# Draining the last two node groups: sharing the final normalisation between ScalarE and VectorE and splitting the last store

A Trainium2 kernel in raw Bass, reviewed for correctness before it was run.

## The reference

~~~python
import numpy as np
import jax
import jax.numpy as jnp
def _softmax(x, axis=-1):
    return jax.nn.softmax(x, axis=axis)
def _gelu(x):
    return jax.nn.gelu(x, approximate=True)
def _silu(x):
    return jax.nn.silu(x)
def _sigmoid(x):
    return jax.nn.sigmoid(x)
def _layernorm(x, axis=-1, eps=1e-05):
    m = jnp.mean(x, axis=axis, keepdims=True)
    v = jnp.var(x, axis=axis, keepdims=True)
    return (x - m) / jnp.sqrt(v + eps)
def _scatter_add(tgt, idx, src, axis=0):
    return tgt.at[idx].add(src)
def _segment_sum(src, seg, n):
    return jax.ops.segment_sum(src, seg, n)
kernel_name = 'mk_gnn_resnorm_d1_gnn_r64_b44a84'
def setup_inputs(seed: int=0):
    np.random.seed(seed)
    _w = jnp.asarray
    def _rec_inputs():
        import jax
        import jax.numpy as jnp
        _gk = jax.random.key(seed)
        x = -0.000202 + 1 * jax.random.normal(jax.random.fold_in(_gk, 1), (100000, 128), jnp.float32)
        src = jax.random.randint(jax.random.fold_in(_gk, 2), (25000,), 0, 100000, jnp.int32)
        dst = jax.random.randint(jax.random.fold_in(_gk, 3), (25000,), 0, 100000, jnp.int32)
        _o = jnp.argsort(dst, stable=True)
        src = src[_o]
        dst = dst[_o]
        return (x, src, dst)
    x, src, dst = _rec_inputs()
    def _L0_gnn_setup():
        import jax, jax.numpy as jnp
        import numpy as np
        N_NODES = 50000
        N_EDGES = 12500
        HID = 128
        key = jax.random.key(seed)
        ks = jax.random.split(key, 10)
        d = HID
        s1 = 1.0 / np.sqrt(2 * d)
        s2 = 1.0 / np.sqrt(d)
        return {'node_features': jax.random.normal(ks[0], (N_NODES, d), dtype=jnp.float32), 'edge_indices': jax.random.randint(ks[1], (N_EDGES, 2), 0, N_NODES, dtype=jnp.int64), 'msg_w1': jax.random.uniform(ks[2], (2 * d, d), jnp.float32, -s1, s1), 'msg_b1': jax.random.uniform(ks[3], (d,), jnp.float32, -s1, s1), 'msg_w2': jax.random.uniform(ks[4], (d, d), jnp.float32, -s2, s2), 'msg_b2': jax.random.uniform(ks[5], (d,), jnp.float32, -s2, s2), 'upd_w1': jax.random.uniform(ks[6], (2 * d, d), jnp.float32, -s1, s1), 'upd_b1': jax.random.uniform(ks[7], (d,), jnp.float32, -s1, s1), 'upd_w2': jax.random.uniform(ks[8], (d, d), jnp.float32, -s2, s2), 'upd_b2': jax.random.uniform(ks[9], (d,), jnp.float32, -s2, s2)}
    _L0_gnn_all = _L0_gnn_setup()
    _L0_gnn_in = {k: v for k, v in _L0_gnn_all.items() if k in ('msg_w1', 'msg_b1', 'msg_w2', 'msg_b2', 'upd_w1', 'upd_b1', 'upd_w2', 'upd_b2')}
    del _L0_gnn_all
    return {'x': x, 'src': src, 'dst': dst, 'L0_gnn_msg_w1': _L0_gnn_in['msg_w1'], 'L0_gnn_msg_b1': _L0_gnn_in['msg_b1'], 'L0_gnn_msg_w2': _L0_gnn_in['msg_w2'], 'L0_gnn_msg_b2': _L0_gnn_in['msg_b2'], 'L0_gnn_upd_w1': _L0_gnn_in['upd_w1'], 'L0_gnn_upd_b1': _L0_gnn_in['upd_b1'], 'L0_gnn_upd_w2': _L0_gnn_in['upd_w2'], 'L0_gnn_upd_b2': _L0_gnn_in['upd_b2']}
def reference(x, src, dst, L0_gnn_msg_w1, L0_gnn_msg_b1, L0_gnn_msg_w2, L0_gnn_msg_b2, L0_gnn_upd_w1, L0_gnn_upd_b1, L0_gnn_upd_w2, L0_gnn_upd_b2):
    import jax
    import jax.numpy as jnp
    def _L0_gnn_ref(node_features, edge_indices, msg_w1, msg_b1, msg_w2, msg_b2, upd_w1, upd_b1, upd_w2, upd_b2):
        import jax, jax.numpy as jnp
        import numpy as np
        N_NODES = 50000
        N_EDGES = 12500
        HID = 128
        src = edge_indices[:, 0]
        dst = edge_indices[:, 1]
        edge_input = jnp.concatenate([node_features[src], node_features[dst]], axis=-1)
        h = jax.nn.relu(edge_input @ msg_w1 + msg_b1)
        message = h @ msg_w2 + msg_b2
        messages = jax.ops.segment_sum(message, dst, num_segments=node_features.shape[0])
        update_input = jnp.concatenate([node_features, messages], axis=-1)
        u = jax.nn.relu(update_input @ upd_w1 + upd_b1)
        return u @ upd_w2 + upd_b2
    edge_index_t = jnp.stack([src, dst], axis=1)
    x = _layernorm(x + _L0_gnn_ref(x, edge_index_t, L0_gnn_msg_w1, L0_gnn_msg_b1, L0_gnn_msg_w2, L0_gnn_msg_b2, L0_gnn_upd_w1, L0_gnn_upd_b1, L0_gnn_upd_w2, L0_gnn_upd_b2), axis=-1)
    return x
_drawn_inputs = setup_inputs
def setup_inputs(seed=0):
    import zlib
    import numpy as np
    out = dict(_drawn_inputs(seed))
    spreads = {}
    factors = {'L0_gnn_msg_w1': 3.481,
     'L0_gnn_msg_b1': 8.0,
     'L0_gnn_msg_w2': 2.77,
     'L0_gnn_msg_b2': 8.0,
     'L0_gnn_upd_b1': 3.846}
    for name, (base, spread) in spreads.items():
        noise = np.random.default_rng([zlib.crc32(name.encode()), seed]).standard_normal(out[name].shape)
        drawn = base * np.exp(spread * noise) if base else spread * noise
        out[name] = jnp.asarray(drawn.astype(out[name].dtype))
    for name, factor in factors.items():
        out[name] = (out[name] * factor).astype(out[name].dtype)
    return out
~~~

## The kernel before

This version passed the check below.

Parts that the change does not touch are left out, as marked.

~~~python
from contextlib import ExitStack
import numpy as np
import concourse.bass as bass
from concourse import mybir
ALU = mybir.AluOpType
ACT = mybir.ActivationFunctionType
F32 = mybir.dt.float32
F32R = mybir.dt.float32r
BF16 = mybir.dt.bfloat16
I32 = mybir.dt.int32
P = 128
QUAD = 4
W = QUAD * P
ROWS = 16
NODES = P * ROWS
EDGES = W
NQ = ROWS // QUAD
RING = 4
PEEL = 5
EPS = 1e-5
TURNS = {0: 0, 1: 1, 2: 2, "src": 3, "dst": 4, 3: 5}
N_TURNS = len(TURNS)
LOWS = {0: 0, 1: 1, 2: 2, "src": 3, "dst": 4, 3: 5}
N_LOWS = len(LOWS)
OUTS = {0: 0, 1: 1, 2: 2, 3: 3, "edge": 4}
N_OUTS = len(OUTS)
BLOCKS = ROWS + QUAD
ACT_RUNS = [range(0, 4), range(4, 6), range(6, 10), range(10, 14)]
ACT_NORM = ACT_RUNS[-1].stop
DVE_RUNS = [range(14, 17), range(17, 19), range(19, 20)]
def gnn_resnorm(nc, x, src, dst, msg_w1, msg_b1, msg_w2, msg_b2, upd_w1, upd_b1, upd_w2, upd_b2, out):
    N, D = x.shape
    E = src.shape[0]
    GROUPS = -(-N // NODES)
    SHORT = GROUPS * NODES - N
    E_PAD = GROUPS * EDGES
    assert D == P and E_PAD >= E and (GROUPS - PEEL) % RING == 0 and SHORT % ROWS == 0
    LOOPS = (GROUPS - PEEL) // RING
    COLS = E_PAD // P
    CHECKS = max(d for d in range(1, P + 1) if (E - 1) % d == 0)
    PART = E_PAD // 16
    FIRST_CHECK = 2 * NODES - SHORT
    FAR = 1 << 20
    CHECKED = GROUPS - 2
    SPLIT = 10
    assert E % SPLIT == 0 and N < FAR
    src_pad = nc.dram_tensor("src_pad", [E_PAD], I32).ap()
    dst_pad = nc.dram_tensor("dst_pad", [E_PAD + 2], I32).ap()
    goes_on = nc.dram_tensor("goes_on", [E_PAD], BF16).ap()
    pairs = nc.dram_tensor("pairs", [E_PAD, 2], I32).ap()
    kept_rows = nc.dram_tensor("kept_rows", [GROUPS * P, QUAD * P], F32).ap()
    kept_index = nc.dram_tensor("kept_index", [GROUPS * P, QUAD], I32).ap()
    with ExitStack() as ctx:
        def sb(name, shape, dt=F32):
            return ctx.enter_context(nc.sbuf_tensor(name, shape, dt))
        def sem(name):
            return ctx.enter_context(nc.semaphore(name))
        def sems(name):
            return [sem(f"{name}{q}") for q in range(RING)]
        turned_ps = ctx.enter_context(nc.psum_tensor("turned_ps", [P, 2, W], F32))
        pre_ps = ctx.enter_context(nc.psum_tensor("pre_ps", [P, 2, W], F32))
        out_ps = ctx.enter_context(nc.psum_tensor("out_ps", [P, 2, W], F32))
        edge_ps = ctx.enter_context(nc.psum_tensor("edge_ps", [P, 2, W], F32))
        w_msg1, w_upd1 = sb("w_msg1", [P, 2, P]), sb("w_upd1", [P, 2, P])
        w_m = w_upd1[:, 1, :]
        HIGH, LOW = 0, 1
        msg1_parts, upd1_parts = (sb(n, [P, 2, 2, P], F32R) for n in ("msg1_parts", "upd1_parts"))
        src_parts, dst_parts, x_parts = (
            [t[:, part, half, :] for part in (HIGH, LOW)]
            for t, half in ((msg1_parts, 0), (msg1_parts, 1), (upd1_parts, 0)))
        w_msg2, w_msg2T, w_fold, w_out, ident = (
# ... lines 72 to 119 left out
        upd1_in, b_u_in, b_row_in, w_out_in, fold_in, message_weights_in, before_in = (
            sem(n) for n in ("upd1_in", "b_u_in", "b_row_in", "w_out_in", "fold_in", "message_weights_in", "before_in"))
        checks_in = sem("checks_in")
        waits_passed = sem("waits_passed")
        ident_made, pads_made, edges_ready = (sem(n) for n in ("ident_made", "pads_made", "edges_ready"))
        consts_made, split_made, rest_made, parts_in = (
            sem(n) for n in ("consts_made", "split_made", "rest_made", "parts_in"))
        set_pe, set_act = sem("set_pe"), sem("set_act")
        x_in, z_stored = sems("x_in"), sems("z_stored")
        src_i_in, dst_i_in, same_in = sems("src_i_in"), sems("dst_i_in"), sems("same_in")
        all_in, falls_made, falls_max, falls_added, unsorted_made = (
            sem(n) for n in ("all_in", "falls_made", "falls_max", "falls_added", "unsorted_made"))
        numbers_made, part_in, part_ready, compared, counted, places_made, placed = (
            sem(n) for n in ("numbers_made", "part_in", "part_ready", "compared", "counted", "places_made", "placed"))
        dst_f_made, number_moved, pair_loaded, col_made, apart, rewritten = (
            sem(n) for n in ("dst_f_made", "number_moved", "pair_loaded", "col_made", "apart", "rewritten"))
        in_order, all_same_made, goes_on_out = (sem(n) for n in ("in_order", "all_same_made", "goes_on_out"))
        checks_made, last_dst_in, far_made, any_far_made = (
            sem(n) for n in ("checks_made", "last_dst_in", "far_made", "any_far_made"))
        src_gathered, dst_gathered, scattered = sems("src_gathered"), sems("dst_gathered"), sems("scattered")
        turned, turn_copied = sem("turned"), sem("turn_copied")
        low_made, weights_high, weights_low = sem("low_made"), sem("weights_high"), sem("weights_low")
        pre_done, u_done = sem("pre_done"), sem("u_done")
        out_done, z_done, stats_done = sem("out_done"), sem("z_done"), sem("stats_done")
        h_pre, h_done, m_pre, m_done = (sem(n) for n in ("h_pre", "h_done", "m_pre", "m_done"))
        sum_done, edge_pre_ps, edge_pre_done, edge_u_done = (
            sem(n) for n in ("sum_done", "edge_pre_ps", "edge_pre_done", "edge_u_done"))
        same_i_done, out_i_done = sem("same_i_done"), sem("out_i_done")
        std_done, scale_done, shift_done = (sem(n) for n in ("std_done", "scale_done", "shift_done"))
        act_normed, dve_normed = sem("act_normed"), sem("dve_normed")
        back_in, back_out = sem("back_in"), sem("back_out")
        def first_node(g):
            return 0 if isinstance(g, int) and g == 0 else NODES * g - SHORT
        def use(i, r):
            return i + r // RING + 1
        def wait(eng, s, value):
            if not isinstance(value, int) or value > 0:
                eng.wait_ge(s, value)
        def wait_alone(eng, s, value):
            wait(eng, s, value)
            if not isinstance(value, int):
                eng.sem_inc(waits_passed, 1)
        def all_groups(eng, group):
            for r in range(PEEL):
                group(0, r)
            with eng.Fori(0, LOOPS) as i:
                for r in range(PEEL, PEEL + RING):
                    group(i, r)
        def block_of(q, b):
            return node_z[:, q, b, :] if b < ROWS else edge_z[:, q, b - ROWS, :]
        def whole(a):
            return a.rearrange("(p c) -> p c", p=P)
        def stores_of(q):
            return 16 * sum(1 for g in range(GROUPS) if g % RING == q) + 16 * (q == 0)
        block = ctx.enter_context(nc.Block())
        @block.sync
        def _(sp):
            def load_x(i, r):
                g, q = RING * i + r, r % RING
                wait(sp, z_done, N_OUTS * (g - RING) + OUTS[3] + 1)
                rows = x[bass.ds(first_node(g), NODES), :].rearrange("(p j) f -> p j f", j=ROWS)
                sp.dma_start(node_x[:, q], rows).then_inc(x_in[q], 16)
            def load_edges(i, r):
                load_ends(i, r)
                load_same(i, r)
            def load_ends(i, r):
                g, q = RING * i + r, r % RING
                if not isinstance(g, int) or g >= RING:
                    wait_alone(sp, src_gathered[q], 16 * QUAD * (use(i, r) - 1))
# ... lines 189 to 195 left out
            def load_same(i, r):
# ... lines 197 to 199 left out
                sp.dma_start(same[:, q, :], row).then_inc(same_in[q], 16)
            def store(i, r):
                g, q = RING * i + r, r % RING
                sp.wait_ge(act_normed, g + 1)
                sp.wait_ge(dve_normed, g + 1)
                if isinstance(g, int) and g == 0:
                    full = (NODES - SHORT) // ROWS
                    for a, b in ((0, full // 8 * 8), (full // 8 * 8, full)):
                        rows = out[a * ROWS:b * ROWS, :].rearrange("(p j) f -> p j f", j=ROWS)
                        sp.dma_start(rows, node_z[a:b, q]).then_inc(z_stored[q], 16)
                    return
                rows = out[bass.ds(first_node(g), NODES), :].rearrange("(p j) f -> p j f", j=ROWS)
                sp.dma_start(rows, node_z[:, q]).then_inc(z_stored[q], 16)
            def lists(name):
                return name.rearrange("(a b) -> a b", a=SPLIT)
# ... lines 215 to 231 left out
            def load_bias(tile, array, loaded):
                with nc.allow_non_contiguous_dma(reason="one bias in a partition"):
                    sp.dma_start(tile[:, :], array.rearrange("(p a) -> p a", a=1)).then_inc(loaded, 16)
            load_bias(b_u, upd_b1, b_u_in)
# ... lines 236 to 248 left out
            with nc.allow_non_contiguous_dma(reason="one destination a group"):
                sp.dma_start(last_dst[:, :], dst_pad[1:E_PAD + 1].rearrange("(a g w) -> a g w", a=1, w=EDGES)[:, :, EDGES - 1]).then_inc(last_dst_in, 16)
            sp.wait_ge(goes_on_out, 16)
            load_same(0, 0)
            load_same(0, 1)
            for r in range(2, PEEL):
                sp.wait_ge(dst_gathered[r - 2], 16 * QUAD)
                load_x(0, r)
                load_edges(0, r)
            store(0, 0)
            with sp.Fori(0, LOOPS) as i:
                for r in range(PEEL, PEEL + RING):
                    load_x(i, r)
                    load_edges(i, r)
                    store(i, r - RING)
            for g in range(GROUPS - RING, GROUPS):
                store(0, g)
            for q in range(RING):
                sp.wait_ge(z_stored[q], stores_of(q))
        @block.tensor
        def _(pe):
            def turn(i, r, what):
                g, q = RING * i + r, r % RING
                order, bank = N_TURNS * g + TURNS[what], TURNS[what] % 2
                rows = {"src": src_x, "dst": dst_x}.get(what, node_x)
                first = 0 if what in ("src", "dst") else QUAD * what
                if what == "src":
                    pe.wait_ge(src_gathered[q], 16 * QUAD * use(i, r))
                elif what == "dst":
                    pe.wait_ge(dst_gathered[q], 16 * QUAD * use(i, r))
                elif what == 0:
                    pe.wait_ge(x_in[q], 16 * use(i, r))
                wait(pe, turn_copied, order - 1)
                before = next(w for w in TURNS if TURNS[w] == (TURNS[what] - 2) % N_TURNS)
                wait(pe, low_made, N_LOWS * (g - (TURNS[what] < 2)) + LOWS[before] + 1)
                for j in range(QUAD):
                    t = pe.transpose(turned_ps[:, bank, j * P:(j + 1) * P], rows[:, q, first + j, :], ident[:, :])
                t.then_inc(turned, 1)
            def product(to, weight, xT, start=True, stop=True, low_ready=lambda: None):
                pe.matmul(to, weight[LOW], xT[:, HIGH, :], start=start, stop=False)
                pe.matmul(to, weight[HIGH], xT[:, HIGH, :], start=False, stop=False)
                low_ready()
                return pe.matmul(to, weight[HIGH], xT[:, LOW, :], start=False, stop=stop)
            def node_pre(i, r, k):
                g = RING * i + r
                pe.wait_ge(turn_copied, N_TURNS * g + TURNS[k] + 1)
                if r == 0:
                    pe.wait_ge(weights_high, 1)
                    pe.wait_ge(weights_low, 1)
                wait(pe, u_done, NQ * g + k - 1)
                product(pre_ps[:, k % 2, :], x_parts, node_xT[:, k % 2],
                        low_ready=lambda: pe.wait_ge(low_made, N_LOWS * g + LOWS[k] + 1)).then_inc(pre_done, 1)
            def rows_out(i, r, what):
                g = RING * i + r
                order, bank = N_OUTS * g + OUTS[what], (r * N_OUTS + OUTS[what]) % 2
                wait(pe, z_done, order - 1)
                if r == 0 and what == 0:
# ... lines 306 to 313 left out
                else:
                    pe.wait_ge(u_done, NQ * g + what + 1)
                    u = node_u[:, what % 2, :]
                for j in range(QUAD):
# ... lines 318 to 320 left out
            def ends_pre(i, r):
# ... lines 322 to 328 left out
                product(edge_ps[:, 0, :], src_parts, src_xT, stop=False,
                        low_ready=lambda: pe.wait_ge(low_made, N_LOWS * g + LOWS["src"] + 1))
                product(edge_ps[:, 0, :], dst_parts, dst_xT, start=False,
                        low_ready=lambda: pe.wait_ge(low_made, N_LOWS * g + LOWS["dst"] + 1)).then_inc(h_pre, 1)
            def message(i, r):
                g = RING * i + r
                pe.wait_ge(h_done, g + 1)
                wait(pe, m_done, g)
                pe.matmul(edge_ps[:, 1, :], w_fold[:, :], edge_h[:, :], start=True, stop=True).then_inc(m_pre, 1)
            def destination_pre(i, r):
                product(edge_ps[:, 0, :], x_parts, dst_xT).then_inc(edge_pre_ps, 1)
            def fold():
# ... lines 341 to 344 left out
                pe.matmul(edge_ps[:, 1, 0:P], w_msg2T[:, :], w_m, start=True, stop=True)
                pe.matmul(edge_ps[:, 1, P:P + 1], w_m, b_msg2[:, :], start=True, stop=True).then_inc(set_pe, 1)
            def group(i, r):
                before = (i, r - 1)
# ... lines 349 to 371 left out
            pe.wait_ge(numbers_made, 1)
            pe.matmul(out_ps[0:1, 1, 0:1], falls_p[:, :], ones_p[0:CHECKS, :], start=True, stop=True).then_inc(falls_added, 1)
            pe.wait_ge(ident_made, 2)
            all_groups(pe, group)
            rows_out(0, GROUPS - 1, 3)
            rows_out(0, GROUPS - 1, "edge")
        @block.scalar
        def _(act):
            def copy_turned(i, r, what):
# ... lines 381 to 388 left out
                    to = dst_xT[:, HIGH, :]
                else:
                    wait(act, pre_done, NQ * g + what - 1)
                    to = node_xT[:, what % 2, HIGH, :]
                act.activation(to, turned_ps[:, bank, :], ACT.Copy).then_inc(turn_copied, 1)
            def node_relu(i, r, k):
                g = RING * i + r
                act.wait_ge(pre_done, NQ * g + k + 1)
                wait(act, out_done, N_OUTS * g + OUTS[k - 2] + 1 if k >= 2 else N_OUTS * (g - 1) + OUTS[k + 2] + 1)
                act.activation(node_u[:, k % 2, :], pre_ps[:, k % 2, :], ACT.Relu, bias=b_u[:, :]).then_inc(u_done, 1)
            def edge_relu(i, r):
                g = RING * i + r
                act.wait_ge(edge_pre_done, g + 1)
                wait(act, out_done, N_OUTS * (g - 1) + OUTS["edge"] + 1)
                act.activation(edge_u[:, :], edge_pre[:, :], ACT.Relu, bias=b_u[:, :]).then_inc(edge_u_done, 1)
            def deviation(i, r):
                g = RING * i + r
                act.wait_ge(stats_done, N_OUTS * (g + 1))
                wait(act, scale_done, g)
                act.activation(std[:, :], stats[:, r % 2, :, 2], ACT.Sqrt, bias=eps[:, :], scale=1.0 / P).then_inc(std_done, 1)
            def normalise(i, r, blocks, last=False):
                g, q = RING * i + r, r % RING
                act.wait_ge(shift_done, g + 1)
                for b in blocks:
                    z = block_of(q, b)
                    n = act.activation(z, z, ACT.Identity, bias=shift[:, r % 2, b:b + 1], scale=scale[:, r % 2, b:b + 1])
                if last:
                    n.then_inc(act_normed, 1)
            def ends_relu(i, r):
                g = RING * i + r
                act.wait_ge(h_pre, g + 1)
                wait(act, m_pre, g)
                act.activation(edge_h[:, :].rearrange("f (p j) -> f j p", j=QUAD),
                               edge_ps[:, 0, :].rearrange("f (j p) -> f j p", j=QUAD), ACT.Relu,
                               bias=b_h[:, :]).then_inc(h_done, 1)
            def message_bias(i, r):
                g = RING * i + r
                act.wait_ge(m_pre, g + 1)
                wait(act, sum_done, g)
                act.activation(edge_m[:, :], edge_ps[:, 1, :], ACT.Identity, bias=b_fold[:, :]).then_inc(m_done, 1)
            def fold():
                act.wait_ge(set_pe, 1)
                act.activation(w_msg2T[:, :], edge_ps[:, 0, 0:P], ACT.Copy).then_inc(set_act, 1)
# ... lines 432 to 438 left out
            def group(i, r):
                before, twice_before = (i, r - 1), (i, r - 2)
                copy_turned(i, r, 0)
                copy_turned(i, r, 1)
                if r == 0:
                    act.wait_ge(b_u_in, 16)
                if r:
                    edge_relu(*before)
                node_relu(i, r, 0)
                copy_turned(i, r, 2)
                if r > 1:
                    normalise(*twice_before, ACT_RUNS[2])
                node_relu(i, r, 1)
                if r == 0:
                    fold()
                if r:
                    deviation(*before)
                copy_turned(i, r, "src")
                copy_turned(i, r, "dst")
                node_relu(i, r, 2)
                if r > 1:
                    normalise(*twice_before, ACT_RUNS[3], last=True)
                ends_relu(i, r)
                copy_turned(i, r, 3)
                if r:
                    normalise(*before, ACT_RUNS[0])
                message_bias(i, r)
                node_relu(i, r, 3)
                if r:
                    normalise(*before, ACT_RUNS[1])
            act.wait_ge(upd1_in, 16)
            act.activation(upd1_parts[:, HIGH], w_upd1[:, :, :], ACT.Copy).then_inc(weights_high, 1)
            all_groups(act, group)
            edge_relu(0, GROUPS - 1)
            for run in ACT_RUNS[2:]:
                normalise(0, GROUPS - 2, run, last=run is ACT_RUNS[-1])
            deviation(0, GROUPS - 1)
            normalise(0, GROUPS - 1, range(0, ACT_NORM), last=True)
        @block.vector
        def _(dve):
            def low_part(i, r, what):
                g = RING * i + r
                bank = TURNS[what] % 2
                to = {"src": src_xT, "dst": dst_xT}[what] if what in ("src", "dst") else node_xT[:, what % 2]
                dve.wait_ge(turn_copied, N_TURNS * g + TURNS[what] + 1)
                dve.tensor_tensor(to[:, LOW, :], turned_ps[:, bank, :], to[:, HIGH, :], ALU.subtract).then_inc(low_made, 1)
            def residual(i, r, what, between=lambda: None):
                g, q = RING * i + r, r % RING
                order, bank = N_OUTS * g + OUTS[what], (r * N_OUTS + OUTS[what]) % 2
                if what == "edge":
                    if not isinstance(g, int) or g >= RING:
                        dve.wait_ge(scattered[q], 16 * QUAD * (use(i, r) - 1))
                    z, rows, b0 = edge_z[:, q], dst_x[:, q], ROWS
                else:
                    if what == 0 and (not isinstance(g, int) or g >= RING):
                        dve.wait_ge(z_stored[q], 16 * (use(i, r) - 1) + 16 * (q == 0))
                    b0 = QUAD * what
                    z, rows = node_z[:, q, b0:b0 + QUAD, :], node_x[:, q, b0:b0 + QUAD, :]
                dve.wait_ge(out_done, order + 1)
                dve.tensor_tensor(z, out_ps[:, bank, :].rearrange("p (j f) -> p j f", j=QUAD), rows, ALU.add).then_inc(z_done, 1)
                between()
                dve.wait_ge(z_done, order + 1)
                for j in range(0, QUAD, 2):
                    s = dve.bn_stats(stats[:, r % 2, b0 + j:b0 + j + 2, :].rearrange("p b s -> p (b s)"),
                                     z[:, j:j + 2, :].rearrange("p b f -> p f b"))
                s.then_inc(stats_done, 1)
            def inverse_deviation(i, r):
                g = RING * i + r
                dve.wait_ge(std_done, g + 1)
                wait(dve, act_normed, g - 1)
                dve.reciprocal(scale[:, r % 2, :], std[:, :]).then_inc(scale_done, 1)
            def shifts(i, r):
                g = RING * i + r
                dve.wait_ge(scale_done, g + 1)
                dve.scalar_tensor_tensor(shift[:, r % 2, :], stats[:, r % 2, :, 1], -1.0, scale[:, r % 2, :], ALU.mult, ALU.mult).then_inc(shift_done, 1)
            def normalise(i, r, blocks, last=False):
                g, q = RING * i + r, r % RING
                dve.wait_ge(shift_done, g + 1)
                for b in blocks:
                    z = block_of(q, b)
                    n = dve.tensor_scalar(z, z, scale[:, r % 2, b:b + 1], shift[:, r % 2, b:b + 1], ALU.mult, ALU.add)
                if last:
                    n.then_inc(dve_normed, 1)
            def same_as_next(i, r):
                g, q = RING * i + r, r % RING
                dve.wait_ge(dst_i_in[q], 16 * use(i, r))
                dve.tensor_tensor(same_i[:, :], dst_i[:, q, 0:QUAD], dst_i[:, q, 1:], ALU.is_equal).then_inc(same_i_done, 1)
            def scatter_index(i, r):
                g, q = RING * i + r, r % RING
                dve.wait_ge(same_i_done, g + 1)
                dve.scalar_tensor_tensor(out_i[:, q, :], same_i[:, :], float(FAR), dst_i[:, q, 0:QUAD],
                                         ALU.mult, ALU.add).then_inc(out_i_done, 1)
            def sum_edges(i, r):
                g = RING * i + r
                dve.wait_ge(m_done, g + 1)
                dve.wait_ge(same_in[r % RING], 16 * use(i, r))
                first = isinstance(g, int) and g == 0
                wait(dve, sum_done, g)
                dve.tensor_tensor_scan(summed[:, r % 2, :], same[:, r % RING, :], edge_m[:, :],
                                       0.0 if first else summed[:, (r - 1) % 2, W - 1:W],
                                       ALU.mult, ALU.add).then_inc(sum_done, 1)
            def edge_update(i, r):
                g = RING * i + r
# ... lines 542 to 544 left out
                dve.tensor_tensor(edge_pre[:, :].rearrange("f (j p) -> f j p", j=QUAD),
                                  edge_ps[:, 0, :].rearrange("f (j p) -> f j p", j=QUAD),
                                  summed[:, r % 2, :].rearrange("f (p j) -> f j p", j=QUAD),
                                  ALU.add).then_inc(edge_pre_done, 1)
            def group(i, r):
                before = (i, r - 1)
                low_part(i, r, 0)
                if r:
                    residual(*before, 3, lambda: low_part(i, r, 1))
                    residual(*before, "edge", lambda: low_part(i, r, 2))
                else:
                    low_part(i, r, 1)
                    low_part(i, r, 2)
                    mark_sums()
                residual(i, r, 0, lambda: same_as_next(*before) if r else None)
                if r == 0:
                    weights_low_part(1, msg1_parts, w_msg1, message_weights_in, 16 * 2)
# ... lines 562 to 604 left out
            def count_places():
# ... lines 606 to 612 left out
                with dve.Fori(0, E_PAD // PART) as part:
# ... lines 614 to 616 left out
                    with dve.Fori(0, COLS) as c:
                        edge, at = dst_f[:, bass.ds(c, 1)], number[:, bass.ds(c, 1)]
                        dve.tensor_scalar(part_hits[:, :], part_f[:, :], edge, None, ALU.is_lt, ALU.add,
                                          accum_out=less[:, bass.ds(c, 1)]).then_inc(compared, 1)
                        dve.tensor_scalar(part_before[:, :], part_number[:, :], at, None, ALU.is_lt).then_inc(compared, 1)
                        dve.wait_ge(compared, part * (3 * COLS) + 3 * c + 2)
                        dve.scalar_tensor_tensor(part_hits[:, :], part_f[:, :], edge, part_before[:, :], ALU.is_equal,
                                                 ALU.mult, accum_out=equal_before[:, bass.ds(c, 1)]).then_inc(compared, 1)
                        dve.wait_ge(compared, part * (3 * COLS) + 3 * c + 3)
                    dve.tensor_tensor(places[:, :], places[:, :], less[:, :], ALU.add).then_inc(counted, 1)
                    dve.wait_ge(counted, part * 3 + 1)
                    dve.tensor_tensor(places[:, :], places[:, :], equal_before[:, :], ALU.add).then_inc(counted, 1)
                    dve.tensor_scalar(number[:, :], number[:, :], float(-PART), None, ALU.add).then_inc(counted, 1)
                    dve.wait_ge(counted, part * 3 + 3)
                dve.tensor_copy(places_i[:, :], places[:, :]).then_inc(placed, 1)
            dve.memset(ones[:, :], 1.0).then_inc(consts_made, 1)
            dve.memset(eps[:, :], EPS).then_inc(consts_made, 1)
            order_edges()
            dve.wait_ge(b_row_in, 16)
            for k in range(3):
                part = b_row[:, k:k + 1, :]
                if k:
                    dve.wait_ge(rest_made, k)
                for j in range(QUAD):
                    c = dve.tensor_copy(b_split[:, k, j:j + 1, :], part)
                c.then_inc(split_made, 1)
                if k < 2:
                    dve.wait_ge(split_made, k + 1)
                    dve.tensor_tensor(b_row[:, k + 1:k + 2, :], part, b_split[:, k, 0:1, :], ALU.subtract).then_inc(rest_made, 1)
            weights_low_part(0, upd1_parts, w_upd1, upd1_in, 16)
            all_groups(dve, group)
            last = (0, GROUPS - 1)
            residual(*last, 3)
            residual(*last, "edge", lambda: same_as_next(*last))
            scatter_index(*last)
            inverse_deviation(*last)
            shifts(*last)
            normalise(*last, range(ACT_NORM, BLOCKS), last=True)
        @block.gpsimd
        def _(pool):
            def gather(i, r):
                g, q = RING * i + r, r % RING
                pool.wait_ge(src_i_in[q], 16 * use(i, r))
                wait_alone(pool, turned, N_TURNS * (g - RING) + TURNS["src"] + 1)
                for j in range(QUAD):
                    pool.indirect_dma_start(src_x[:, q, j, :], None, x[:, :],
                                            bass.IndirectOffsetOnAxis(ap=src_i[:, q, j:j + 1], axis=0),
                                            bounds_check=N - 1, oob_is_err=False).then_inc(src_gathered[q], 16)
                pool.wait_ge(dst_i_in[q], 16 * use(i, r))
                wait_alone(pool, z_done, N_OUTS * (g - RING) + OUTS["edge"] + 1)
                for j in range(QUAD):
                    pool.indirect_dma_start(dst_x[:, q, j, :], None, x[:, :],
                                            bass.IndirectOffsetOnAxis(ap=dst_i[:, q, j:j + 1], axis=0),
                                            bounds_check=N - 1, oob_is_err=False).then_inc(dst_gathered[q], 16)
            def scatter(q, rows, index, done):
                for j in range(QUAD):
                    pool.indirect_dma_start(out[:, :], bass.IndirectOffsetOnAxis(ap=index[:, j:j + 1], axis=0),
                                            rows[:, j, :], None,
                                            bounds_check=N - 1, oob_is_err=False).then_inc(done, 16)
            def edge_rows_made(g):
                wait_alone(pool, act_normed, g + 1)
                wait_alone(pool, dve_normed, g + 1)
                wait_alone(pool, out_i_done, g + 1)
            def nodes_stored(i, r):
                q = r % RING
                wait_alone(pool, z_stored[q], 16 * use(i, r) + 16 * (q == 0))
            def near(g):
                return pool.value_load(far[:, bass.ds(g, 1)]) < 1
            def scatter_if_stored(i, r):
                g, q = RING * i + r, r % RING
                edge_rows_made(g)
                nodes_stored(i, r + 1)
                with pool.If(near(g)):
                    scatter(q, edge_z[:, q], out_i[:, q], scattered[q])
                with pool.Else():
                    rows = kept_rows[bass.ds(P * g, P), :].rearrange("p (j f) -> p j f", j=QUAD)
                    pool.dma_start(rows, edge_z[:, q]).then_inc(scattered[q], 16 * (QUAD - 1))
                    pool.dma_start(kept_index[bass.ds(P * g, P), :], out_i[:, q]).then_inc(scattered[q], 16)
            def group(i, r):
                gather(i, r)
                scatter_if_stored(i, r - PEEL)
            def place_edges():
# ... lines 699 to 709 left out
                with pool.Fori(0, COLS) as c:
# ... lines 711 to 713 left out
                    pool.indirect_dma_start(pairs[:, :], bass.IndirectOffsetOnAxis(ap=place_col[:, :], axis=0),
                                            pair_col[:, :], None, bounds_check=E_PAD - 1, oob_is_err=False).then_inc(rewritten, 16)
                    wait_alone(pool, rewritten, 16 * c + 16)
                done = 16 * COLS
# ... lines 718 to 732 left out
            pool.affine_select(ident[:, :], ident[:, :], [[-1, P]], ALU.not_equal, 1.0, base=0,
                               channel_multiplier=1).then_inc(ident_made, 1)
            pool.iota(checked_to[:, :], [[NODES, GROUPS]], base=FIRST_CHECK, channel_multiplier=0).then_inc(checks_made, 1)
            pool.wait_ge(unsorted_made, 1)
            with pool.If(pool.value_load(unsorted[:, :]) > 0):
                place_edges()
                pool.sem_inc(in_order, 1)
            with pool.Else():
                pool.sem_inc(in_order, 1)
            for r in range(PEEL):
                gather(0, r)
            pool.wait_ge(any_far_made, 1)
            with pool.Fori(0, LOOPS) as i:
                for r in range(PEEL, PEEL + RING):
                    group(i, r)
            for g in range(GROUPS - PEEL, CHECKED):
                scatter_if_stored(0, g)
            nodes_stored(0, GROUPS - 1)
            for g in range(CHECKED, GROUPS):
                edge_rows_made(g)
                scatter(g % RING, edge_z[:, g % RING], out_i[:, g % RING], scattered[g % RING])
            for q in range(RING):
                pool.wait_ge(scattered[q], 16 * QUAD * sum(1 for g in range(GROUPS) if g % RING == q))
            pool.wait_ge(any_far_made, 1)
            with pool.If(pool.value_load(any_far[:, :]) > 0):
                with pool.Fori(0, CHECKED) as g:
                    with pool.If(near(g)):
                        idle = src_pad[0:EDGES].rearrange("(p j) -> p j", j=QUAD)
                        pool.dma_start(back_i[:, :], idle).then_inc(back_in, 32)
                        wait_alone(pool, back_in, 32 * g + 32)
                        pool.dma_start(back_i[:, :], idle).then_inc(back_out, 16 * QUAD)
                    with pool.Else():
                        rows = kept_rows[bass.ds(P * g, P), :].rearrange("p (j f) -> p j f", j=QUAD)
                        pool.dma_start(back_rows[:, :, :], rows).then_inc(back_in, 16)
                        pool.dma_start(back_i[:, :], kept_index[bass.ds(P * g, P), :]).then_inc(back_in, 16)
                        wait_alone(pool, back_in, 32 * g + 32)
# ... lines 769 to 772 left out
_INS = ["x", "src", "dst", "L0_gnn_msg_w1", "L0_gnn_msg_b1", "L0_gnn_msg_w2", "L0_gnn_msg_b2",
        "L0_gnn_upd_w1", "L0_gnn_upd_b1", "L0_gnn_upd_w2", "L0_gnn_upd_b2"]
def kernel(**inputs):
    import concourse.bacc as bacc
    from concourse.bass_utils import run_bass_kernel_spmd
    nc = bacc.Bacc("TRN2", target_bir_lowering=False, num_devices=1)
    arrays, args = {}, []
    for name in _INS:
        a = np.ascontiguousarray(inputs[name])
        arrays[f"in_{name}"] = a
        args.append(nc.dram_tensor(f"in_{name}", a.shape, mybir.dt.from_np(a.dtype), kind="ExternalInput").ap())
    shape = inputs["x"].shape
    args.append(nc.dram_tensor("out_0", shape, F32, kind="ExternalOutput").ap())
# ... lines 786 to 789 left out
~~~

## The change

After the main loop, the last two groups leave a serial tail of statistics, normalisation and stores. The change shortens it: VectorE takes blocks 10 to 13 of the next-to-last group. The last group's node statistics are finished before its edge rows, and its sixteen node blocks are divided evenly between ScalarE and VectorE. The last group's rows then go out in two DMAs of eight blocks each, so the first half can leave while the second is still being normalised. New semaphores `helped` and `half_normed` tell the sync engine when each piece is ready.

~~~diff
--- before.py
+++ after.py
@@ -27,8 +27,10 @@
 BLOCKS = ROWS + QUAD
 ACT_RUNS = [range(0, 4), range(4, 6), range(6, 10), range(10, 14)]
 ACT_NORM = ACT_RUNS[-1].stop
 DVE_RUNS = [range(14, 17), range(17, 19), range(19, 20)]
+ACT_END, DVE_END = [range(6, 8), range(8, 10)], [range(10, 12), range(12, 14)]
+ACT_HALVES, DVE_HALVES = [range(0, 4), range(8, 12)], [range(4, 8), range(12, 16)]
 def gnn_resnorm(nc, x, src, dst, msg_w1, msg_b1, msg_w2, msg_b2, upd_w1, upd_b1, upd_w2, upd_b2, out):
     N, D = x.shape
     E = src.shape[0]
     GROUPS = -(-N // NODES)
@@ -146,8 +148,9 @@
             sem(n) for n in ("sum_done", "edge_pre_ps", "edge_pre_done", "edge_u_done"))
         same_i_done, out_i_done = sem("same_i_done"), sem("out_i_done")
         std_done, scale_done, shift_done = (sem(n) for n in ("std_done", "scale_done", "shift_done"))
         act_normed, dve_normed = sem("act_normed"), sem("dve_normed")
+        helped, half_normed = sem("helped"), sem("half_normed")
         back_in, back_out = sem("back_in"), sem("back_out")
         def first_node(g):
             return 0 if isinstance(g, int) and g == 0 else NODES * g - SHORT
         def use(i, r):
@@ -169,9 +172,9 @@
             return node_z[:, q, b, :] if b < ROWS else edge_z[:, q, b - ROWS, :]
         def whole(a):
             return a.rearrange("(p c) -> p c", p=P)
         def stores_of(q):
-            return 16 * sum(1 for g in range(GROUPS) if g % RING == q) + 16 * (q == 0)
+            return 16 * sum(1 + (g in (0, GROUPS - 1)) for g in range(GROUPS) if g % RING == q)
         block = ctx.enter_context(nc.Block())
         @block.sync
         def _(sp):
             def load_x(i, r):
@@ -260,10 +263,20 @@
                 for r in range(PEEL, PEEL + RING):
                     load_x(i, r)
                     load_edges(i, r)
                     store(i, r - RING)
-            for g in range(GROUPS - RING, GROUPS):
+            for g in range(GROUPS - RING, GROUPS - 2):
                 store(0, g)
+            sp.wait_ge(helped, 1)
+            store(0, GROUPS - 2)
+            g, q = GROUPS - 1, (GROUPS - 1) % RING
+            rows = out[first_node(g):first_node(g) + NODES, :].rearrange("(p j) f -> p j f", j=ROWS)
+            half = ROWS // 2
+            sp.wait_ge(half_normed, 2)
+            sp.dma_start(rows[:, 0:half], node_z[:, q, 0:half]).then_inc(z_stored[q], 16)
+            sp.wait_ge(half_normed, 3)
+            sp.wait_ge(act_normed, GROUPS)
+            sp.dma_start(rows[:, half:], node_z[:, q, half:]).then_inc(z_stored[q], 16)
             for q in range(RING):
                 sp.wait_ge(z_stored[q], stores_of(q))
         @block.tensor
         def _(pe):
@@ -400,21 +413,22 @@
                 g = RING * i + r
                 act.wait_ge(edge_pre_done, g + 1)
                 wait(act, out_done, N_OUTS * (g - 1) + OUTS["edge"] + 1)
                 act.activation(edge_u[:, :], edge_pre[:, :], ACT.Relu, bias=b_u[:, :]).then_inc(edge_u_done, 1)
-            def deviation(i, r):
-                g = RING * i + r
-                act.wait_ge(stats_done, N_OUTS * (g + 1))
+            def deviation(i, r, blocks=slice(0, BLOCKS), quads=N_OUTS):
+                g = RING * i + r
+                act.wait_ge(stats_done, N_OUTS * g + quads)
                 wait(act, scale_done, g)
-                act.activation(std[:, :], stats[:, r % 2, :, 2], ACT.Sqrt, bias=eps[:, :], scale=1.0 / P).then_inc(std_done, 1)
+                act.activation(std[:, blocks], stats[:, r % 2, blocks, 2], ACT.Sqrt, bias=eps[:, :], scale=1.0 / P).then_inc(std_done, 1)
             def normalise(i, r, blocks, last=False):
                 g, q = RING * i + r, r % RING
                 act.wait_ge(shift_done, g + 1)
                 for b in blocks:
                     z = block_of(q, b)
-                    n = act.activation(z, z, ACT.Identity, bias=shift[:, r % 2, b:b + 1], scale=scale[:, r % 2, b:b + 1])
+                    scaled = act.activation(z, z, ACT.Identity, bias=shift[:, r % 2, b:b + 1], scale=scale[:, r % 2, b:b + 1])
                 if last:
-                    n.then_inc(act_normed, 1)
+                    scaled.then_inc(act_normed, 1)
+                return scaled
             def ends_relu(i, r):
                 g = RING * i + r
                 act.wait_ge(h_pre, g + 1)
                 wait(act, m_pre, g)
@@ -468,13 +482,16 @@
                     normalise(*before, ACT_RUNS[1])
             act.wait_ge(upd1_in, 16)
             act.activation(upd1_parts[:, HIGH], w_upd1[:, :, :], ACT.Copy).then_inc(weights_high, 1)
             all_groups(act, group)
-            edge_relu(0, GROUPS - 1)
-            for run in ACT_RUNS[2:]:
-                normalise(0, GROUPS - 2, run, last=run is ACT_RUNS[-1])
-            deviation(0, GROUPS - 1)
-            normalise(0, GROUPS - 1, range(0, ACT_NORM), last=True)
+            last, before = (0, GROUPS - 1), (0, GROUPS - 2)
+            normalise(*before, ACT_END[0])
+            edge_relu(*last)
+            normalise(*before, ACT_END[1], last=True)
+            deviation(*last, slice(0, ROWS), quads=NQ)
+            normalise(*last, ACT_HALVES[0]).then_inc(half_normed, 1)
+            deviation(*last, slice(ROWS, BLOCKS))
+            normalise(*last, ACT_HALVES[1], last=True)
         @block.vector
         def _(dve):
             def low_part(i, r, what):
                 g = RING * i + r
@@ -501,25 +518,26 @@
                 for j in range(0, QUAD, 2):
                     s = dve.bn_stats(stats[:, r % 2, b0 + j:b0 + j + 2, :].rearrange("p b s -> p (b s)"),
                                      z[:, j:j + 2, :].rearrange("p b f -> p f b"))
                 s.then_inc(stats_done, 1)
-            def inverse_deviation(i, r):
-                g = RING * i + r
-                dve.wait_ge(std_done, g + 1)
+            def inverse_deviation(i, r, blocks=slice(0, BLOCKS), n=1):
+                g = RING * i + r
+                dve.wait_ge(std_done, g + n)
                 wait(dve, act_normed, g - 1)
-                dve.reciprocal(scale[:, r % 2, :], std[:, :]).then_inc(scale_done, 1)
-            def shifts(i, r):
-                g = RING * i + r
-                dve.wait_ge(scale_done, g + 1)
-                dve.scalar_tensor_tensor(shift[:, r % 2, :], stats[:, r % 2, :, 1], -1.0, scale[:, r % 2, :], ALU.mult, ALU.mult).then_inc(shift_done, 1)
-            def normalise(i, r, blocks, last=False):
-                g, q = RING * i + r, r % RING
-                dve.wait_ge(shift_done, g + 1)
+                dve.reciprocal(scale[:, r % 2, blocks], std[:, blocks]).then_inc(scale_done, 1)
+            def shifts(i, r, blocks=slice(0, BLOCKS), n=1):
+                g = RING * i + r
+                dve.wait_ge(scale_done, g + n)
+                dve.scalar_tensor_tensor(shift[:, r % 2, blocks], stats[:, r % 2, blocks, 1], -1.0, scale[:, r % 2, blocks], ALU.mult, ALU.mult).then_inc(shift_done, 1)
+            def normalise(i, r, blocks, last=False, n=1):
+                g, q = RING * i + r, r % RING
+                dve.wait_ge(shift_done, g + n)
                 for b in blocks:
                     z = block_of(q, b)
-                    n = dve.tensor_scalar(z, z, scale[:, r % 2, b:b + 1], shift[:, r % 2, b:b + 1], ALU.mult, ALU.add)
+                    scaled = dve.tensor_scalar(z, z, scale[:, r % 2, b:b + 1], shift[:, r % 2, b:b + 1], ALU.mult, ALU.add)
                 if last:
-                    n.then_inc(dve_normed, 1)
+                    scaled.then_inc(dve_normed, 1)
+                return scaled
             def same_as_next(i, r):
                 g, q = RING * i + r, r % RING
                 dve.wait_ge(dst_i_in[q], 16 * use(i, r))
                 dve.tensor_tensor(same_i[:, :], dst_i[:, q, 0:QUAD], dst_i[:, q, 1:], ALU.is_equal).then_inc(same_i_done, 1)
@@ -645,14 +663,20 @@
                     dve.tensor_tensor(b_row[:, k + 1:k + 2, :], part, b_split[:, k, 0:1, :], ALU.subtract).then_inc(rest_made, 1)
             weights_low_part(0, upd1_parts, w_upd1, upd1_in, 16)
             all_groups(dve, group)
             last = (0, GROUPS - 1)
-            residual(*last, 3)
-            residual(*last, "edge", lambda: same_as_next(*last))
-            scatter_index(*last)
-            inverse_deviation(*last)
-            shifts(*last)
-            normalise(*last, range(ACT_NORM, BLOCKS), last=True)
+            before = (0, GROUPS - 2)
+            residual(*last, 3, lambda: normalise(*before, DVE_END[0]))
+            normalise(*before, DVE_END[1]).then_inc(helped, 1)
+            inverse_deviation(*last, slice(0, ROWS))
+            same_as_next(*last)
+            shifts(*last, slice(0, ROWS))
+            residual(*last, "edge", lambda: scatter_index(*last))
+            normalise(*last, DVE_HALVES[0]).then_inc(half_normed, 1)
+            normalise(*last, DVE_HALVES[1]).then_inc(half_normed, 1)
+            inverse_deviation(*last, slice(ROWS, BLOCKS), n=2)
+            shifts(*last, slice(ROWS, BLOCKS), n=2)
+            normalise(*last, range(ROWS, BLOCKS), last=True, n=2)
         @block.gpsimd
         def _(pool):
             def gather(i, r):
                 g, q = RING * i + r, r % RING
@@ -746,9 +770,9 @@
                 for r in range(PEEL, PEEL + RING):
                     group(i, r)
             for g in range(GROUPS - PEEL, CHECKED):
                 scatter_if_stored(0, g)
-            nodes_stored(0, GROUPS - 1)
+            pool.wait_ge(z_stored[(GROUPS - 1) % RING], stores_of((GROUPS - 1) % RING))
             for g in range(CHECKED, GROUPS):
                 edge_rows_made(g)
                 scatter(g % RING, edge_z[:, g % RING], out_i[:, g % RING], scattered[g % RING])
             for q in range(RING):
~~~

## The check

The check is the build for the chip, then a run in the instruction-level simulator with its race detector on. The run must end, and the outputs must be finite and agree with the reference within bounds. The ways it can end:

A. it passes
B. a data race: two accesses to the same memory (SBUF, PSUM or DRAM) that nothing orders, a PSUM bank conflict among them
C. a semaphore race: a wait that different increments can meet, or an increment or clear that is not ordered with a wait and can change what the wait sees
D. deadlock or hang: instructions wait on each other for ever, whether the build finds the cycle, the simulator stops, or the run times out
E. NaN or inf turns up in an output or on the way
F. wrong values: finite, but they differ from the reference by more than the check allows
G. a read of memory that was never written or still holds another tile's data, or an access out of bounds
H. the build refuses the kernel: no space, an operand or instruction that the hardware rules do not allow, or a check of the builder such as low-precision accumulation
I. the chip stops the program with an error

## The review, before the run

With N = 100000 and E = 25000, GROUPS = 49 and LOOPS = 11. The last group is g = 48 (q = 0, parity 0) and the one before is g = 47 (q = 3, parity 1).

**`half_normed`, the least trusted place.** There are three increments:
- A1: ScalarE after blocks 0–3, `normalise(*last, ACT_HALVES[0]).then_inc(half_normed, 1)`.
- D1: VectorE after blocks 4–7.
- D2: VectorE after blocks 12–15.

The sync engine runs `sp.wait_ge(half_normed, 2)` and then stores `node_z[:, q, 0:half]`, blocks 0–7. That needs A1 and D1, but the value 2 is also reached by D1 and D2.

A search for an order from A1 to D2 finds none:
- A1 waits for `shift_done` 49, which VectorE raises.
- VectorE then runs `residual(*last, "edge", ...)`, which waits for `scattered`, `out_done` and its own `z_done`.
- `out_done` 245 depends on ScalarE's `edge_relu(*last)`, which precedes A1 and so says nothing of it.
- VectorE's next wait on ScalarE is `std_done` 50 in `inverse_deviation(..., n=2)`. That increment follows A1, but VectorE waits for it only after D2 is issued.

If ScalarE is late, the DMA reads blocks 0–3 unnormalised or during their rewrite. VectorE has the edge residual to do first, so A1 may well come first in a run and the numbers may be right, but only timing does that. The Trainium skill's "Trainium Architecture — The Big Picture" says engines are ordered only through semaphores. A count of 2 does not identify its producers. The detector should object to this wait.

The second-half wait is sound. `half_normed` 3 needs all three increments, and `act_normed` 49 covers blocks 8–11.

**`helped` and group 47.** ScalarE covers 0–5 in the loop and 6–9 in `ACT_END`. VectorE covers 10–13 in `DVE_END` and 14–19 in the loop. The store of 47 waits for `helped` 1, `act_normed` 48 and `dve_normed` 48. Safe.

**`std_done`, `scale_done`, `shift_done`.** Each counts 49 for columns 0:16 and 50 for 16:20, with one engine incrementing each. The waits use `n=1` and `n=2` accordingly. The second `deviation` waits on `scale_done` only for 48, but it writes std[16:20] and VectorE's first `reciprocal` reads std[0:16]; the columns are disjoint. Safe.

**`stats_done`.** `quads=NQ` gives 5·48+4 = 244, reached after quad 3 of group 48. The second call waits for 245. ScalarE reads blocks 0:16 before VectorE, past its wait for `std_done` 49, writes 16:20. Safe.

**Reuse of `scale` and `shift` at parity 0.** `act_normed` ≥ 47 shows that ScalarE finished group 46. VectorE's help for 47 reads parity 1. Safe.

**`z_stored[0]`.** Thirteen groups plus two extra DMAs give 15·16 = 240, matching `stores_of`. Pool and the final sync wait both ask for 240. VectorE's earlier wait for group 48 asks for 208, the total through group 44. Safe.

**Scatter order.** `scatter_if_stored(0, 46)` already waits for 47's store (192 on q = 3). Pool then waits for both stores of 48 before the last two scatters. Safe.

**`out_i`.** `scatter_index(*last)` now runs inside the edge residual, after its `scattered` wait, so slot 0 is free. `same_as_next` precedes it and `same_i_done` 49 is waited for. Safe.

**Deadlock.** ScalarE needs VectorE's quad-3 statistics, which need only PE output and group 47's shifts. VectorE then needs `std_done` 49, which ScalarE issues without needing later VectorE work. The edge half follows in the same order. No cycle.

**Shapes.** `first_node(48)` is 97952 and the rows end at 100000. Both DMA sides are [128, 8, 128]. Two more semaphores should fit. Numerics are the same formulas.

Chances: A 0.13, B 0.09, C 0.71, D 0.02, E 0.01, F 0.02, G 0.01, H 0.01, I 0.00.

Forecast: C.

## The result

The version failed with a semaphore race.

~~~text
SemaphoreRace: SP (I-336) waits for semaphore $201 half_normed >= 2, which can be met by Activation (I-2289) (incremented it to 1), DVE (I-3138) (incremented it to 2) and also by DVE (I-3138) (incremented it to 2), DVE (I-3143) (incremented it to 3): on hardware the wait may pass after either.
~~~

## The repair

A later version passed the same check. Against the failing version:

~~~diff
--- before.py
+++ after.py
@@ -143,19 +143,19 @@
         low_made, weights_high, weights_low = sem("low_made"), sem("weights_high"), sem("weights_low")
         pre_done, u_done = sem("pre_done"), sem("u_done")
         out_done, z_done, stats_done = sem("out_done"), sem("z_done"), sem("stats_done")
         h_pre, h_done, m_pre, m_done = (sem(n) for n in ("h_pre", "h_done", "m_pre", "m_done"))
         sum_done, edge_pre_ps, edge_pre_done, edge_u_done = (
             sem(n) for n in ("sum_done", "edge_pre_ps", "edge_pre_done", "edge_u_done"))
         same_i_done, out_i_done = sem("same_i_done"), sem("out_i_done")
         std_done, scale_done, shift_done = (sem(n) for n in ("std_done", "scale_done", "shift_done"))
         act_normed, dve_normed = sem("act_normed"), sem("dve_normed")
-        helped, half_normed = sem("helped"), sem("half_normed")
+        helped, act_half, dve_half = sem("helped"), sem("act_half"), sem("dve_half")
         back_in, back_out = sem("back_in"), sem("back_out")
         def first_node(g):
             return 0 if isinstance(g, int) and g == 0 else NODES * g - SHORT
         def use(i, r):
             return i + r // RING + 1
         def wait(eng, s, value):
             if not isinstance(value, int) or value > 0:
                 eng.wait_ge(s, value)
         def wait_alone(eng, s, value):
@@ -265,22 +265,23 @@
                     load_edges(i, r)
                     store(i, r - RING)
             for g in range(GROUPS - RING, GROUPS - 2):
                 store(0, g)
             sp.wait_ge(helped, 1)
             store(0, GROUPS - 2)
             g, q = GROUPS - 1, (GROUPS - 1) % RING
             rows = out[first_node(g):first_node(g) + NODES, :].rearrange("(p j) f -> p j f", j=ROWS)
             half = ROWS // 2
-            sp.wait_ge(half_normed, 2)
+            sp.wait_ge(act_half, 1)
+            sp.wait_ge(dve_half, 1)
             sp.dma_start(rows[:, 0:half], node_z[:, q, 0:half]).then_inc(z_stored[q], 16)
-            sp.wait_ge(half_normed, 3)
             sp.wait_ge(act_normed, GROUPS)
+            sp.wait_ge(dve_half, 2)
             sp.dma_start(rows[:, half:], node_z[:, q, half:]).then_inc(z_stored[q], 16)
             for q in range(RING):
                 sp.wait_ge(z_stored[q], stores_of(q))
         @block.tensor
         def _(pe):
             def turn(i, r, what):
                 g, q = RING * i + r, r % RING
                 order, bank = N_TURNS * g + TURNS[what], TURNS[what] % 2
                 rows = {"src": src_x, "dst": dst_x}.get(what, node_x)
@@ -482,19 +483,19 @@
                     normalise(*before, ACT_RUNS[1])
             act.wait_ge(upd1_in, 16)
             act.activation(upd1_parts[:, HIGH], w_upd1[:, :, :], ACT.Copy).then_inc(weights_high, 1)
             all_groups(act, group)
             last, before = (0, GROUPS - 1), (0, GROUPS - 2)
             normalise(*before, ACT_END[0])
             edge_relu(*last)
             normalise(*before, ACT_END[1], last=True)
             deviation(*last, slice(0, ROWS), quads=NQ)
-            normalise(*last, ACT_HALVES[0]).then_inc(half_normed, 1)
+            normalise(*last, ACT_HALVES[0]).then_inc(act_half, 1)
             deviation(*last, slice(ROWS, BLOCKS))
             normalise(*last, ACT_HALVES[1], last=True)
         @block.vector
         def _(dve):
             def low_part(i, r, what):
                 g = RING * i + r
                 bank = TURNS[what] % 2
                 to = {"src": src_xT, "dst": dst_xT}[what] if what in ("src", "dst") else node_xT[:, what % 2]
                 dve.wait_ge(turn_copied, N_TURNS * g + TURNS[what] + 1)
@@ -665,20 +666,20 @@
             all_groups(dve, group)
             last = (0, GROUPS - 1)
             before = (0, GROUPS - 2)
             residual(*last, 3, lambda: normalise(*before, DVE_END[0]))
             normalise(*before, DVE_END[1]).then_inc(helped, 1)
             inverse_deviation(*last, slice(0, ROWS))
             same_as_next(*last)
             shifts(*last, slice(0, ROWS))
             residual(*last, "edge", lambda: scatter_index(*last))
-            normalise(*last, DVE_HALVES[0]).then_inc(half_normed, 1)
-            normalise(*last, DVE_HALVES[1]).then_inc(half_normed, 1)
+            normalise(*last, DVE_HALVES[0]).then_inc(dve_half, 1)
+            normalise(*last, DVE_HALVES[1]).then_inc(dve_half, 1)
             inverse_deviation(*last, slice(ROWS, BLOCKS), n=2)
             shifts(*last, slice(ROWS, BLOCKS), n=2)
             normalise(*last, range(ROWS, BLOCKS), last=True, n=2)
         @block.gpsimd
         def _(pool):
             def gather(i, r):
                 g, q = RING * i + r, r % RING
                 pool.wait_ge(src_i_in[q], 16 * use(i, r))
                 wait_alone(pool, turned, N_TURNS * (g - RING) + TURNS["src"] + 1)
~~~

## Why

The fault is one semaphore counting two engines. `half_normed` is incremented in three places for the last group, g = 48:

- ScalarE, after blocks 0–3: `normalise(*last, ACT_HALVES[0]).then_inc(half_normed, 1)`
- VectorE, after blocks 4–7: `normalise(*last, DVE_HALVES[0]).then_inc(half_normed, 1)`
- VectorE, after blocks 12–15: `normalise(*last, DVE_HALVES[1]).then_inc(half_normed, 1)`

The sync engine executes `sp.wait_ge(half_normed, 2)` and then issues the DMA of `node_z[:, q, 0:half]`, which is blocks 0–7. It needs the first two increments. The value 2 is also reached by VectorE's two increments alone.

The message lists these two ways. In the first, Activation brings the count to 1 and DVE I-3138 to 2. In the second, the count is met by DVE I-3138 together with DVE I-3143. The two DVE numbers differ by five, which fits the `wait_ge` and four `tensor_scalar` instructions of the second `normalise` call. The recorded values 1, 2, 3 show that in the simulated run ScalarE came first. The detector objected to the order that the code permits.

Nothing shown makes VectorE's second increment follow ScalarE's:

- Both engines start this work after `shift_done` 49, which VectorE raises.
- VectorE's edge residual waits for `out_done` 245. That depends on ScalarE's `edge_relu(*last)`, which stands before the ScalarE increment and so says nothing of it.
- The first ScalarE event after that increment is the second `deviation`, giving `std_done` 50. VectorE waits for it in `inverse_deviation(*last, slice(ROWS, BLOCKS), n=2)`, which stands after both VectorE increments.

So VectorE may finish blocks 4–7 and 12–15 while ScalarE is still rewriting blocks 0–3 in place, and the first-half DMA is then free to read them.

The repair replaces `half_normed` by `act_half` and `dve_half`. ScalarE alone increments `act_half`, and VectorE alone increments `dve_half`, in queue order. The first store now waits with `sp.wait_ge(act_half, 1)` and `sp.wait_ge(dve_half, 1)`, which name the completion of blocks 0–3 and of blocks 4–7. The second VectorE increment can no longer stand in for the ScalarE one. This cures the missing order; it does not merely quiet the check.

The second store exchanges `half_normed >= 3` for `dve_half >= 2`, and keeps `act_normed >= GROUPS`. The old wait at 3 was not ambiguous, since only three increments exist. Its change follows from the renaming, and moving it after the `act_normed` wait has no bearing on the fault.

The repair leaves the rest of the change alone: `helped`, `stores_of`, the split `deviation`, `inverse_deviation` and `shifts`, the early `scatter_index`, and Pool's wait on `z_stored`. The later version passed with them as they were.

The evidence does not settle whether the failing version's output values were right in that run, nor how often the bad order would occur. Making VectorE wait for `std_done` 50 before blocks 12–15 should also supply the order; this was not run.

## On a chip

Yes, it could do harm: if ScalarE lags, the DMA may store blocks 0–3 of the last group unnormalised or half rewritten, silently. This rests on the code, which has no other order between those writes and the DMA, and on the Trainium skill page "Trainium Architecture — The Big Picture", which says that engines run in parallel and synchronise only through semaphores. No chip run is shown, and how likely the bad order is there is not known.

## The review in hindsight

The review forecast C and named the very wait that the tool reported. The deciding step was "the value 2 is also reached by D1 and D2", followed by a search for any edge from ScalarE's increment to VectorE's second one. It did not stop at the likely order. It noted that `edge_relu(*last)` precedes the ScalarE increment, and that the `std_done` 50 wait comes only after D2.

It also said that ScalarE "may well come first in a run". The message bears this out: Activation is recorded as bringing the count to 1. The race was reported all the same, as an ambiguous wait. A read of the wrong bytes need not have occurred in that run.

Its judgement that the wait at 3 was sound holds, since only three increments exist; the one message shown concerns the wait at 2. The passages it called safe were left unchanged by the repair, and the later version passed. No real flaw is found in the reasoning.

## What to carry to other kernels

When two engines increment one semaphore, list every increment that could ever reach it and ask whether a wait below the total can be met by the wrong subset. A wait for the full total, on a semaphore that nothing clears or decrements, can be met only by all of the increments. For a wait below the total, check that an order between the producers rules out the wrong subset, or give each engine its own semaphore. When a store is split so that its first part leaves early, check the early wait in particular, and look for an actual wait between the engines, because a simulated run in the expected order does not supply one.
